# A change to a kernel

A Trainium2 kernel in raw Bass. Each change is traced through the code before it is run; then its result is given, and at the end why.

## The inputs

The reference program's inputs, by name, type and shape:

~~~text
x: float32 [8, 256, 1024]
itok_B_2_6: int32 [8]
itok_B_1_7: int32 [8]
L0_cond_W_gate: float32 [2752, 1024]
L0_cond_W_up: float32 [2752, 1024]
L0_cond_W_down: float32 [1024, 2752]
L0_cond_A_gate: float32 [1, 16, 16, 1024]
L0_cond_B_gate: float32 [1, 16, 2752, 16]
L0_cond_A_up: float32 [1, 16, 16, 1024]
L0_cond_B_up: float32 [1, 16, 2752, 16]
L0_cond_A_down: float32 [1, 16, 16, 2752]
L0_cond_B_down: float32 [1, 16, 1024, 16]
L1_cond_weight: float32 [1024, 1024]
L1_cond_bias: float32 [1024]
L1_cond_lora_a_weights: float32 [8, 16, 1024]
L1_cond_lora_b_weights: float32 [8, 1024, 16]
L1_cond_scaling_factors: float32 [8]
~~~

## The kernel

This version passes the check below. Parts that the changes do not touch are left out, as marked.

~~~python
from contextlib import ExitStack
import concourse.bass as bass
from concourse import mybir
F32 = mybir.dt.float32
F32R = mybir.dt.float32r
ACT = mybir.ActivationFunctionType
ALU = mybir.AluOpType
P = 128
Q = 32
NQ = P // Q
KT = 8
KP = KT // 2
TT = 512
T = 1024
HALVES = 2
RAW = 3
# ... lines 17 to 23 stand in the diff
MOVES = {"P1": "B11", "P2": "B21", "P3": "B22", "P4": "T4", "P5": "T1", "P6": "T2", "P7": "T3"}
PLAIN = 2
REGIONS = ["B11", "B21", "T2", "B22", "T1", "T3", "T4"]
def build(nc, x, l0_index, l1_index, w_gate, w_up, w_down, a_gate, b_gate, a_up, b_up, a_down, b_down,
          w_out, bias_in, a_out, b_out, scale_in, out):
    NB, NS, H = x.shape
    F = w_gate.shape[0]
    R = a_gate.shape[2]
    HQ = H // NQ
    FB = 256
    FULL = F // P
    UNITS = FULL + 1
    ALL = HALVES * UNITS
    HC = P // 2
    BLOCKS = 11
# ... lines 39 to 41 left out
    act_d = nc.dram_tensor("act_scratch", [UNITS, P, HALVES * T], F32, kind="Internal").ap()
    tt_d = nc.dram_tensor("sums_scratch", [4, BLOCKS - 1, P, HALVES * TT], F32, kind="Internal").ap()
    xt_d = nc.dram_tensor("xt_scratch", [KT, P, HALVES * T], F32, kind="Internal").ap()
    with ExitStack() as ctx:
        def sem(name):
            return ctx.enter_context(nc.semaphore(name))
        base = -(-nc.sbuf_base // 64) * 64
        ctx.enter_context(nc.sbuf_tensor("arena", [P, 212832 // 4], F32))
        def at(name, offset, shape, dtype=F32):
            return nc.alloc_sbuf_tensor_at(name, shape, dtype, offset=base + offset)
# ... lines 52 to 62 left out
        p1buf, qbuf, vbuf0, c21buf, s1buf = (at(n, 180224 + 2048 * j, [P, TT]) for j, n in enumerate(
            ("p1buf", "qbuf", "vbuf0", "c21buf", "s1buf")))
        vbuf1 = at("vbuf1", 147456, [P, TT])
        t1buf = at("t1buf", 209632, [P, TT])
        AG = [at(f"AG{p}", 172032 + 4096 * (1 - p), [P, KT, 2, 2, Q], F32R) for p in range(2)]
        Tm = [at("Tm_g", 190464, [96, T], F32R), at("Tm_u", 194560, [96, T], F32R)]
        Bf = [at(f"Bf{j}", 198656 + 2048 * j, [96, 2, 2, P], F32R) for j in range(2)]
# ... lines 70 to 81 stand in the diff
        Wd = at("Wd", 131072, [P, 2, 2, KT, P], F32R)
        act_full = at("act_full", 172032, [P, 2, HALVES * T], F32R)
        act_last = at("act_last", 188416, [P, HALVES * T], F32R)
        stage = [at(f"stage{j}", 114688 + 8192 * j, [P, HALVES * T]) for j in range(2)]
        turned = [at("turned0", 155648, [P, 1024]), at("turned1", 151552, [P, 1024])]
        tw_down = at("tw_down", 114688, [Q, HALVES * T])
        Td = at("Td", 122880, [96, HALVES * T], F32R)
        Bd = [at(f"Bd{p}", 65536 + 4096 * p, [96, KT, P], F32R) for p in range(4)]
# ... lines 90 to 141 left out
            def after(self, name):
                return self.value[name]
# ... lines 144 to 182 left out
        ITEMS = [(U, item, s) for U, s in STAGES for item in USES[s]]
        w_at = {(U, item): n for n, (U, item, _) in enumerate(ITEMS)}
        w_hi, w_lo = sem("w_hi"), sem("w_lo")
        first_full = {"G": sem("first_gate"), "U": sem("first_up")}
# ... lines 187 to 195 left out
        act_stored = [sem(f"act_stored{c}") for c in range(2)]
# ... lines 197 to 201 left out
        t_made, t_stored = ([sem(f"{n}{i + 1}") for i in range(4)] for n in ("t_made", "t_stored"))
# ... lines 203 to 207 left out
        T_OF = {"P2": ("B21", 1, 0), "P1": ("B11", 0, 0), "P3": ("B22", 1, 1), "P7": ("B12", 0, 1)}
        B_STAGES = [(g, name, h) for g in range(2) for name in PRODUCTS for h in range(2)]
        STEPS = GROUP * len(B_STAGES)
        def raw_at_step(q):
# ... lines 212 to 219 left out
                items.append(("D", 8 + (q - 61) // 2, (q - 61) % 2))
            if q in (90, 92):
                items.append(("D", BLOCKS - 1, (q - 90) // 2))
# ... lines 223 to 229 stand in the diff
                h, u = divmod(U, UNITS)
                if u == 0:
                    if h == 1:
                        order += [("x", 1, 6), ("x", 1, 7)]
                    order += [("Ag", h, 1), ("G", U + 1), ("b", h, 0), ("U", U + 1)]
# ... lines 235 to 269 left out
            return 8 if item[0] == "G" and half_tile(item[1]) else 4
# ... lines 271 to 294 left out
        def wait_stage(eng, U, stage):
            eng.wait_ge(pe_a.sem, pe_a.after((U, stage)))
# ... lines 297 to 299 left out
        MOVING = []
# ... lines 301 to 314 left out
        mv_loaded = [sem(f"mv_loaded{j}") for j in range(STAGING)]
        def wait_mv_low(eng, n):
            order = mv_lo_d if mv_by_vector(n) else mv_lo_p
            eng.wait_ge(order.sem, order.after(n))
# ... lines 319 to 358 left out
        T_STAGES = [s for s, (g, name, h) in enumerate(B_STAGES) if name in T_OF]
        tb_added = Order("tb_added", T_STAGES)
# ... lines 361 to 369 left out
        bb = BLOCKS - 1
# ... lines 371 to 376 left out
        pair_of = {s: n % 4 for n, s in enumerate(B_OPEN)}
        before_in_pair = {s: B_OPEN[n - 4] if n >= 4 else None for n, s in enumerate(B_OPEN)}
        T_ORDER = [i for i in RAW_ORDER if i[0] in ("Bd", "Al", "Wo") or i[:2] == ("D", BLOCKS - 1)]
        t_at = {item: n for n, item in enumerate(T_ORDER)}
        MADE = [i for i in T_ORDER if i not in (("Al",), ("Wo", 1))]
        MADE[MADE.index(("Wo", 0)) + 1:MADE.index(("Wo", 0)) + 1] = [("Wo", 1), ("Al",)]
# ... lines 383 to 390 stand in the diff
        td_copied, td_before, td_summed, td_masked, td_hi, td_lo = (sem(n) for n in (
            "td_copied", "td_before", "td_summed", "td_masked", "td_hi", "td_lo"))
# ... lines 393 to 410 left out
        def wait_turned(eng, item):
# ... lines 412 to 420 left out
            elif kind == "b":
                eng.wait_ge(b_turned, BLOCKS * item[1] + item[2] + 1)
# ... lines 423 to 428 left out
            else:
                eng.wait_ge(it_turned, t_at[item] + 1)
# ... lines 431 to 469 left out
        def load_first(eng, kind, w):
            rows = w.rearrange("(g i) m -> i g m", i=Q)
            for c in range(NQ):
                eng.dma_start(raw_first[kind][c * Q:(c + 1) * Q, :].rearrange("i (q m) -> i q m", q=NQ),
                              rows[:, 0:2 * NQ:2, c * HQ:(c + 1) * HQ]).then_inc(first_full[kind], 16)
# ... lines 475 to 480 left out
        def store_out(eng, m, c, qs=range(NQ)):
# ... lines 482 to 490 left out
        def _(eng):
# ... lines 492 to 499 left out
            def turn_tile(item):
                kind, U = item
                if U == 0:
                    eng.wait_ge(first_full[kind], NQ * 16)
# ... lines 504 to 520 left out
                V.transpose(dst[:, :, :].rearrange("p k (q i) -> p k q i", q=NQ),
                            src[:, :].rearrange("p (q k i) -> p k q i", q=NQ, k=KT)).then_inc(done, 1)
# ... lines 523 to 531 left out
            def sums(U, which):
# ... lines 533 to 535 left out
                for i in which:
# ... lines 537 to 543 left out
                    elif i == 2:
# ... lines 545 to 547 left out
                        V.tensor_tensor(s2, s1, a11, ALU.subtract).then_inc(s_ready[1], 1)
                    elif i == 3:
                        V.tensor_tensor(s3, a11, a21, ALU.subtract).then_inc(s_ready[2], 1)
                    else:
                        eng.wait_ge(s_ready[1], seven_half(U))
                        V.tensor_tensor(s4, a12, s2, ALU.subtract).then_inc(s_ready[3], 1)
# ... lines 554 to 562 left out
            def turn_x(item):
                kind, h, n = item
                if kind == "x" and h == 0 and n >= 2:
                    first = n // 2 * 2
                    eng.wait_ge(x_first_full[first], NQ * 16)
# ... lines 568 to 614 left out
            def turn_ag(item):
                _, h, p = item
# ... lines 617 to 623 left out
            def turn_b(item):
                _, h, b = item
# ... lines 626 to 713 left out
            def add_v_third(U):
                vb = vbuf_of(U)
                wait_stage(eng, U, "P5")
# ... lines 717 to 789 left out
                turn_tile(("G", U + 1))
# ... lines 791 to 809 left out
                turn_tile(("G", U + 1))
# ... lines 811 to 835 left out
                turn_tile(("G", U + 1))
# ... lines 837 to 845 left out
            def unit(U):
# ... lines 847 to 854 left out
                turn_tile(("G", U + 1))
# ... lines 856 to 876 left out
                if h == 0 and u == FULL - 1:
                    turn_tile(("G", U + 2))
# ... lines 879 to 884 stand in the diff
            def last_unit(U):
                h = U // UNITS
                second_act(U - 1)
                if h == 0:
# ... lines 889 to 891 left out
                    x_low(1, "B21", 0)
                    turn_ag(("Ag", 1, 0))
# ... lines 894 to 905 stand in the diff
                dst = turned[n % 2]
                if n < 2:
                    eng.wait_ge(sw_lo, still_at[0, "P7", 4] + 1)
# ... lines 909 to 915 stand in the diff
                    V.transpose(dst[:, :], src[:, :]).then_inc(it_turned, 1)
                elif item[0] == "Bd":
                    V.transpose(dst[0:Q, :].rearrange("p (i j) -> p j i", j=Q),
                                src[0:Q, :].rearrange("p (b j r) -> p j b r", b=2, r=R)).then_inc(it_turned, 1)
                elif item[0] == "Al":
                    V.transpose(dst[:, :].rearrange("p (k w i) -> p w k i", k=KT, w=4),
                                src[:, :].rearrange("p (w k i) -> p w k i", k=KT, w=4)).then_inc(it_turned, 1)
                else:
                    V.transpose(dst[:, :].rearrange("p (k q i) -> p k q i", k=KT, q=NQ),
                                src[:, :].rearrange("p (q k i) -> p k q i", q=NQ, k=KT)).then_inc(it_turned, 1)
            def turn_down(bb, e):
                src = take(("D", bb, e))
                if bb < 2:
                    eng.wait_ge(spilled, 4 * 16)
                elif bb < 4:
                    wait_stage(eng, ALL - 1, "C")
                elif bb < 6:
                    wait_w_low(eng, ALL - 1, "S")
                    for i in range(4):
                        eng.wait_ge(s_ready[i], (seven if i > 1 else seven_half)(ALL - 1))
                elif bb == 6:
                    eng.wait_ge(act2_done, ALL)
                    for c in range(2):
                        eng.wait_ge(act_stored[c], 16 * ALL)
                        eng.wait_ge(t_stored[2 + c], 16 * HALVES * (BLOCKS - 1))
                elif bb == 7:
                    wait_stage(eng, ALL - 1, "C")
                    eng.wait_ge(act1_done, ALL)
                else:
                    eng.wait_ge(sw_lo, still_at[0, "P7", bb - len(DW)] + 1)
                    eng.wait_ge(sw_sum.sem, sw_sum.after((0, "P7", bb - len(DW))))
                for c in range(2):
                    last = V.transpose(
                        DW[bb % len(DW)][:, c, :, e * 64:(e + 1) * 64].rearrange("p k (q i) -> p q k i", q=2),
                        src[:, :].rearrange("p (q k c i) -> p c q k i", q=2, k=KT, c=2)[:, c])
                last.then_inc(dw_turned.up((bb, e)), 1)
            def down_sum(item):
# ... lines 953 to 958 left out
                elif name == "P6":
                    eng.wait_ge(sw_lo, still_at[g, "P5", j] + 1)
                    eng.wait_ge(sw_sum.sem, sw_sum.after((g, "P5", j)))
                    V.tensor_tensor(a22, a22, a11, ALU.subtract).then_inc(sw_sum.up(item), 1)
                elif name == "P3":
                    eng.wait_ge(sw_lo, still_at[g, "P2", j] + 1)
                    eng.wait_ge(sw_sum.sem, sw_sum.after((g, "P6", j)))
                    V.tensor_tensor(a12, a12, a22, ALU.subtract).then_inc(sw_sum.up(item), 1)
                else:
                    eng.wait_ge(sw_lo, still_at[g, "P1", j] + 1)
                    eng.wait_ge(sw_sum.sem, sw_sum.after((g, "P6", j)))
                    V.tensor_tensor(a11, a11, a21, ALU.subtract).then_inc(sw_sum.up(item), 1)
# ... lines 971 to 987 left out
            def read_t_bank(s):
# ... lines 989 to 993 left out
                if ("t", h, p) in written:
                    eng.wait_ge(tb_added.sem, tb_added.after(written["t", h, p]))
                    V.tensor_tensor(tacc[:, cols], tacc[:, cols], src, ALU.add).then_inc(tb_added.up(s), 1)
                else:
                    V.tensor_copy(tacc[:, cols], src).then_inc(tb_added.up(s), 1)
                written["t", h, p] = s
            def add_residual(item):
                _, pr, k = item
# ... lines 1002 to 1007 left out
            def down_step(q):
                s, banks = banks_at_step(q) if q >= 0 else (0, ())
                for p in banks:
                    read_bank(s, p)
                    if p == 0 and s in T_STAGES:
                        read_t_bank(s)
                for item in raw_at_step(q):
                    if item[0] == "r":
                        add_residual(item)
                for n in range(len(MOVING)):
                    if mv_step(n) == q and mv_by_vector(n):
                        moving_low(n)
                if 0 <= q < STEPS and B_STAGES[q // GROUP][2] == 0:
                    g, name, _ = B_STAGES[q // GROUP]
                    at_ = still_at[g, name, g * GROUP + q % GROUP] + GROUP
                    if at_ < len(STILL) and STILL[at_] in sw_sum.value:
                        down_sum(STILL[at_])
                for item in raw_at_step(q):
                    if item[0] == "D" and item[1] < BLOCKS - 1:
                        turn_down(*item[1:])
                    elif item[0] != "r":
                        turn_item(item)
                for bb in range(1, BLOCKS):
                    if AD_STEP[bb] == q:
# ... lines 1032 to 1045 stand in the diff
                    for q in range(NQ):
                        groups = (slice(q, q + 5 - q // 2 * 2, 4 - q // 2 * 2) if bb == BLOCKS - 1 else
# ... lines 1048 to 1054 stand in the diff
                src = ps[pair_of[s]]
                eng.wait_ge(pe_b.sem, pe_b.after(s))
                if k == "t":
                    eng.wait_ge(td_before, pr + 1)
                    for p in range(2):
                        one, part = tw_down[:, pr * T:][:, p * TT:(p + 1) * TT], src[:, p * TT:(p + 1) * TT]
# ... lines 1061 to 1068 left out
            def td_mask(pr):
                eng.wait_ge(td_summed, 3 * pr + 2)
                eng.wait_ge(b_added.sem, b_added.after((BLOCKS - 1, "t", pr)))
# ... lines 1072 to 1075 left out
            def last_low(pr):
                cols = slice(pr * T, (pr + 1) * T)
                eng.wait_ge(last_hi, pr + 1)
                V.tensor_tensor(act_last[HC:P, cols], stage[1][0:HC, cols], act_last[0:HC, cols].bitcast(F32),
                                ALU.subtract).then_inc(last_lo, 1)
            def td_first(pr):
                cols = slice(pr * T, (pr + 1) * T)
                eng.wait_ge(td_copied, pr + 1)
                V.tensor_tensor(tw_down[:, cols], tw_down[:, cols], tacc[0:Q, cols], ALU.add).then_inc(td_before, 1)
# ... lines 1085 to 1089 left out
            def x1_low(pr, k):
                eng.wait_ge(x1_hi, pr * KT + k + 1)
                V.tensor_tensor(X1lo[pr][:, k, :], acc[pr][:, k, :],
                                X1hi[pr][k // 4][:, k % 4, :].bitcast(F32), ALU.subtract).then_inc(x1_lo_d, 1)
            def last_block():
                for s in B_CLOSE:
                    _, k, pr = s
                    add_down(s)
                    if (k, pr) == ("t", 0):
# ... lines 1099 to 1104 stand in the diff
                        td_low(1, 0)
                        td_low(1, 1)
                    elif (k, pr) in ((1, 0), (3, 0)):
                        bd_low(2 + k // 2)
                    elif (k, pr) == (0, 1):
                        turn_item(("Wo", 0))
# ... lines 1111 to 1114 left out
            def turn_bo(k):
                src = take(("Lb", k))
                if k == 0:
                    eng.wait_ge(pe_b.sem, pe_b.after((BLOCKS - 1, KT - 1, 1)))
# ... lines 1119 to 1121 left out
            def bo_low(k):
                eng.wait_ge(bo_hi, k + 1)
                V.tensor_tensor(Bo[k % 2][2 * Q:3 * Q, :, :], bo_turned[:, :].rearrange("p (w m) -> p w m", w=4),
                                Bo[k % 2][0:Q, :, :].bitcast(F32), ALU.subtract).then_inc(bo_lo, 1)
# ... lines 1126 to 1139 left out
            def out_first(m):
                k, pr = divmod(m, 2)
                if k == 0:
                    eng.wait_ge(bias_loaded, NQ * 16)
# ... lines 1144 to 1151 left out
            def out_turn(m, c):
                k, pr = divmod(m, 2)
                stores = k // 2 * 2 + pr
                if stores:
                    eng.wait_ge(out_stored[c], stores * (NQ * 16))
# ... lines 1157 to 1169 left out
            def last_out(m):
                k, pr = divmod(m, 2)
                eng.wait_ge(co_before, m + 1)
                for c in range(2):
                    one = co[pr][:, k % 2, c * TT:(c + 1) * TT]
                    eng.wait_ge(out_done, m + 1 + c)
                    V.tensor_tensor(one, one, ps[C_PAIRS[m]][:, c * TT:(c + 1) * TT], ALU.add).then_inc(co_done, 1)
# ... lines 1177 to 1206 left out
            turn_tile(("G", 0))
# ... lines 1208 to 1223 left out
                    unit(U)
                else:
                    last_unit(U)
# ... lines 1227 to 1238 stand in the diff
        @block.sync
        def _(sp):
            l0, l1 = {}, {}
            def batch_indices(table, batches):
                found, rows = ((l0, a_gate.shape[1]), (l1, a_out.shape[0]))[table]
                for b in batches:
                    found[b] = sp.value_load(indices[:, table * NB + b:table * NB + b + 1], min_val=0,
                                             max_val=rows - 1)
            def slot(item):
                n = raw_at[item]
                if n >= RAW:
                    wait_turned(sp, RAW_ORDER[n - RAW])
# ... lines 1251 to 1275 left out
            def load_x(item):
                _, h, n = item
# ... lines 1278 to 1289 left out
            def load_ag(item):
                _, h, p = item
# ... lines 1292 to 1294 left out
            def load_b(item):
                _, h, b = item
# ... lines 1297 to 1303 left out
            def load_down(item):
                _, bb, e = item
# ... lines 1306 to 1332 left out
            def load_bo(item):
                k = item[1]
                buf, filled = slot(item)
                for b in range(NB):
                    src = b_out[bass.ds(l1[b], 1), :, :].rearrange("o (c k i) r -> (o k) i c r", c=NQ, k=KT)[k]
                    sp.dma_start(buf[0:Q, 0:512].rearrange("i (p c b r) -> i p c b r", p=4, c=NQ, b=2)[
                        :, b // 2, :, b % 2, :], src).then_inc(filled, 16)
            def load_ad(bb):
                if bb == 0:
# ... lines 1342 to 1384 stand in the diff
                    elif item[0] == "Bd":
# ... lines 1386 to 1392 stand in the diff
                    load_stage(0)
                    load_stage(1)
            in_steps = [item for q in range(-3, STEPS) for item in raw_at_step(q)]
            for item in RAW_ORDER:
                kind = item[0]
                if kind == "G":
# ... lines 1399 to 1408 left out
                elif item == ("Ag", 0, 0):
                    sp.wait_ge(indices_loaded, 2 * 16)
# ... lines 1411 to 1415 left out
                elif kind == "b":
                    load_b(item)
                    if item == ("b", 0, 3):
                        batch_indices(1, range(NB))
                        for b in range(NB):
                            factor = scale_in.rearrange("(n o) -> n o", o=1)[bass.ds(l1[b], 1), :]
                            sp.dma_start(scale_row[:, b:b + 1], factor.to_broadcast([Q, 1]),
                                         allow_slow_non_contiguous=True).then_inc(scale_loaded, 16)
                elif item in in_steps:
                    continue
                elif kind == "D":
# ... lines 1427 to 1432 stand in the diff
                elif kind == "Bd":
                    load_bd(item)
# ... lines 1435 to 1441 left out
            for c in range(2):
                sp.wait_ge(out_stored[c], KT * NQ * 16)
        @block.scalar
        def _(eng):
# ... lines 1446 to 1455 left out
            def w_high(U, item):
# ... lines 1457 to 1459 left out
                if n >= RING:
                    earlier, _, stage_ = ITEMS[n - RING]
                    wait_stage(eng, earlier, stage_)
# ... lines 1463 to 1470 left out
                src, hi, _ = w_places(U, item)
# ... lines 1472 to 1521 left out
            def store_act(U):
                h, u = divmod(U, UNITS)
                rows = slice(0, HC if half_tile(U) else P)
                for c, (done, buf) in enumerate(((act1_done, c21buf), (act2_done, vbuf_of(U)))):
                    eng.wait_ge(done, U + 1)
                    eng.dma_start(act_d[u, rows, h * T + c * TT:h * T + (c + 1) * TT], buf[rows, :]
                                  ).then_inc(act_stored[c], 16)
            def store_t(U, i):
                h, u = divmod(U, UNITS)
                eng.wait_ge(t_made[i], h * (BLOCKS - 1) + u // 2 + 1)
                eng.dma_start(tt_d[i, u // 2, :, h * TT:(h + 1) * TT], (t1buf, t1buf, vbuf0, c21buf)[i][:, :]
                              ).then_inc(t_stored[i], 16)
# ... lines 1534 to 1537 left out
            def b_high(U):
                u = U % UNITS
                eng.wait_ge(b_turned, U // UNITS * BLOCKS + u // 2 + 1)
                if U >= 2:
                    wait_stage(eng, *last_stage(U - 2))
                for w in range(2):
                    if u == FULL:
                        A.activation(Bf[u % 2][:, w, :, (1 - w) * HC:(2 - w) * HC], zeros[:, :, :], ACT.Copy)
                    for r in range(2):
                        rows = slice(r * Q, (r + 1) * Q)
                        src, home, _ = b_places(u, w, slice(w * Q, (w + 1) * Q), rows, rows)
                        last = A.activation(home, src, ACT.Copy)
                last.then_inc(bf_hi, 1)
            def t_copy(h, p):
                wait_stage(eng, h * UNITS, f"A{p}")
                if h == 1:
                    for c in range(2):
                        eng.wait_ge(act_stored[c], 16 * UNITS)
# ... lines 1556 to 1658 left out
            def last_unit(U):
                h = U // UNITS
                if h == 1:
                    silu_second(U - 1)
                copy_p1(U)
                if h == 0:
# ... lines 1665 to 1680 stand in the diff
                    wait_step(eng, MOVING[n - T_RING][0])
                else:
                    wait_stage(eng, ALL - 2, "P7")
                A.activation(Tr[n % T_RING][:, 0, :], st[n % STAGING][:, :], ACT.Copy).then_inc(mv_hi, 1)
            def still_high(item):
# ... lines 1686 to 1691 left out
                else:
                    wait_stage(eng, ALL - 2, "P4")
# ... lines 1694 to 1708 left out
            def item_high(item):
                eng.wait_ge(it_turned, t_at[item] + 1)
# ... lines 1711 to 1718 left out
                else:
                    eng.wait_ge(pe_b.sem, pe_b.after((BLOCKS - 1, KT - 1, 1)))
                for g in range(2):
                    src, hi, _ = item_places(item, g)
                    A.activation(hi, src, ACT.Copy).then_inc(it_hi.up((item, g)), 1)
            def down_step(q):
# ... lines 1725 to 1731 stand in the diff
                for bb in range(1, BLOCKS):
                    if q == (AD_STEP[bb] + 1 if bb < BLOCKS - 1 else STEPS - 3):
                        ad_high(bb)
                if q == 94:
                    item_high(("D", BLOCKS - 1, 0))
                    item_high(("D", BLOCKS - 1, 1))
                if q in (STEPS - 7, STEPS - 6):
# ... lines 1739 to 1744 stand in the diff
                src = turned[t_at["Bd", p] % 2][0:Q, :].rearrange("p (q k i) -> p q k i", q=NQ, k=KT)
                for r in range(2):
                    last = A.activation(Bd[p][r * Q:(r + 1) * Q, :, :].rearrange("p k (q i) -> p q k i", q=NQ),
                                        src, ACT.Copy)
                last.then_inc(it_hi.up((("Bd", p), 0)), 1)
            def ad_high(bb):
                eng.wait_ge(ad_turned, bb + 1)
                if bb >= GROUP:
                    wait_step(eng, GROUP * B_STAGES.index(((bb - GROUP) // GROUP, "P7", 1)) + bb % GROUP)
                else:
                    wait_stage(eng, ALL - 2, "P4")
                    eng.wait_ge(x_hi.sem, x_hi.after((1, "T4", 1)))
                    eng.wait_ge(x_lo_d.sem, x_lo_d.after((1, "T4", 1)))
# ... lines 1758 to 1764 stand in the diff
                for p in range(2):
                    cols = slice(pr * T + p * TT, pr * T + (p + 1) * TT)
                    eng.wait_ge(td_masked, 2 * pr + p + 1)
# ... lines 1768 to 1770 left out
            def x1_high(pr, k):
                eng.wait_ge(b_added.sem, b_added.after((BLOCKS - 1, k, pr)))
                if pr == 0 and k < 4:
                    wait_step(eng, STEPS - 1)
                elif pr == 0:
                    eng.wait_ge(pe_b.sem, pe_b.after((BLOCKS - 1, "t", 1)))
                else:
                    eng.wait_ge(pe_b.sem, pe_b.after((BLOCKS - 1, KT - 1, 1)))
                A.activation(X1hi[pr][k // 4][:, k % 4, :], acc[pr][:, k, :], ACT.Copy).then_inc(x1_hi, 1)
            def bo_high(k):
# ... lines 1781 to 1783 left out
                else:
                    eng.wait_ge(pe_b.sem, pe_b.after((BLOCKS - 1, KT - 1, 1)))
# ... lines 1786 to 1820 left out
                    last_unit(U)
            silu_second(ALL - 1)
# ... lines 1823 to 1832 stand in the diff
            bd_high(3)
            for k in range(1, 6):
# ... lines 1835 to 1863 left out
            for c in range(2):
                eng.wait_ge(out_stored[c], KT * NQ * 16)
        @block.gpsimd
        def _(eng):
            G = nc.gpsimd
# ... lines 1869 to 1876 left out
            eng.affine_select(out=parity[:, :, 0], in_=parity[:, :, 0], compare_op=ALU.is_ge, fill=0.0,
                              base=R - 1, pattern=[[0, 4]], channel_multiplier=-1).then_inc(pick_set, 1)
            eng.affine_select(out=parity[:, :, 1], in_=parity[:, :, 1], compare_op=ALU.is_ge, fill=0.0,
                              base=-R, pattern=[[0, 4]], channel_multiplier=1).then_inc(pick_set, 1)
            eng.wait_ge(pick_set, 3)
            G.tensor_scalar(pick_half[:, :], pick[:, :], 0.5, None, ALU.mult).then_inc(pick_ready, 1)
            made = [0]
            def w_low(U, item):
# ... lines 1885 to 1889 left out
                G.tensor_tensor(low, src, hi.bitcast(F32), ALU.subtract).then_inc(w_lo, 1)
            def x_low(h, name, kq):
                eng.wait_ge(x_hi.sem, x_hi.after((h, name, kq)))
                G.tensor_tensor(x_home(name, kq, 1), x_source(name, kq), x_home(name, kq, 0).bitcast(F32),
                                ALU.subtract).then_inc(x_lo_p.up((h, name, kq)), 1)
            def ag_low(h, p):
                eng.wait_ge(ag_hi, 2 * h + p + 1)
                G.tensor_tensor(AG[p][:, :, :, 1, :], ts[:, :].rearrange("p (k w r) -> p k w r", k=KT, w=2),
                                AG[p][:, :, :, 0, :].bitcast(F32), ALU.subtract).then_inc(ag_lo, 1)
# ... lines 1899 to 1926 left out
            def still_low(item):
                src, slot = still_places(item)
                eng.wait_ge(sw_hi, still_at[item] + 1)
                G.tensor_tensor(slot[:, 1, :, :], src, slot[:, 0, :, :].bitcast(F32), ALU.subtract
                                ).then_inc(sw_lo, 1)
            def full_low(pr):
                cols = slice(pr * T, (pr + 1) * T)
# ... lines 1934 to 1944 stand in the diff
                for bb in range(1, BLOCKS):
                    if q == (AD_STEP[bb] + 1 if bb < BLOCKS - 1 else STEPS - 3):
                        ad_low(bb)
                if q == 94:
                    item_low(("D", BLOCKS - 1, 0))
                    item_low(("D", BLOCKS - 1, 1))
                if q in (STEPS - 7, STEPS - 6):
                    full_low(q - STEPS + 7)
            def item_low(item):
                for g in range(2):
                    eng.wait_ge(it_hi.sem, it_hi.after((item, g)))
# ... lines 1956 to 1958 left out
            def ad_low(bb):
                eng.wait_ge(ad_hi, bb + 1)
                G.tensor_tensor(Ad[bb % GROUP][:, :, :, 1, :], Ad_turned[:, :, :, :],
                                Ad[bb % GROUP][:, :, :, 0, :].bitcast(F32), ALU.subtract).then_inc(ad_lo, 1)
            def x1_low(pr, k):
                eng.wait_ge(x1_hi, pr * KT + k + 1)
                G.tensor_tensor(X1lo[pr][:, k, :], acc[pr][:, k, :],
                                X1hi[pr][k // 4][:, k % 4, :].bitcast(F32), ALU.subtract).then_inc(x1_lo_p, 1)
# ... lines 1967 to 1985 left out
                    w_low(U + 1, "A11")
                    w_low(U + 1, "A12")
# ... lines 1988 to 1993 stand in the diff
            item_low(("Wo", 1))
            item_low(("Al",))
            for k in range(0, KT, 2):
                x1_low(1, k)
            eng.wait_ge(scale_loaded, NB * 16)
            G.tensor_tensor(pick_scale[:, :], scale_row[:, :], pick[:, :], ALU.mult).then_inc(pick_ready, 1)
# ... lines 2000 to 2002 left out
        def _(eng):
# ... lines 2004 to 2197 left out
            def down_step(q):
                s, j = divmod(q, GROUP)
                g, name, h = B_STAGES[s]
                block_ = g * GROUP + j
                n = mv_at[q, B_USES[name]]
                slot, moving = Sr[j], Tr[n % T_RING]
                eng.wait_ge(sw_lo, still_at[g, name, block_] + 1)
                wait_mv_low(eng, n)
                for p in range(4):
                    if j == 0 and before_in_bank[s, p] is not None:
                        wait_bank_read(eng, *before_in_bank[s, p])
                    elif j == 0 and bank_of(s, p) < 4:
                        eng.wait_ge(silu1_done, ALL - 1)
                        eng.wait_ge(c21_done, seven(ALL - 1))
                        eng.wait_ge(c12_done, seven(ALL - 1))
                        eng.wait_ge(c22d_done, seven(ALL - 1))
                    elif j == 0 and bank_of(s, p) < 6:
                        eng.wait_ge(act1_done, ALL)
                    elif j == 0:
                        eng.wait_ge(v_done, seven_half(ALL - 1))
                    for wl, xl in THREE:
                        last = matmul(bank_b(bank_of(s, p)), slot[:, wl, p, :], moving[:, xl, :],
                                      start=(j == 0 and (wl, xl) == (0, 0)),
                                      stop=(j == GROUP - 1 and (wl, xl) == (1, 0)))
                    if j == GROUP - 1:
                        last.then_inc(pe_s.up(("bank", s, p)), 1)
                if name in T_OF:
                    source, c, p = T_OF[name]
                    n = mv_at[q, source]
                    wait_mv_low(eng, n)
                    eng.wait_ge(ad_lo, block_ + 1)
                    if j == 0 and s == T_STAGES[0]:
                        eng.wait_ge(c22d_done, seven(ALL - 1))
                    elif j == 0:
                        eng.wait_ge(tb_added.sem, tb_added.after(T_STAGES[T_STAGES.index(s) - 1]))
                    for l in range(2):
                        last = matmul(bank_b(7)[0:2 * Q, :],
                                      Ad[block_ % GROUP][:, c, 2 * h + p, :, :].rearrange("p l r -> p (l r)"),
                                      Tr[n % T_RING][:, l, :], start=(j == 0 and l == 0),
                                      stop=(j == GROUP - 1 and l == 1))
                    if j == GROUP - 1:
                        last.then_inc(pe_s.up(("t", s)), 1)
                if j < GROUP - 1:
                    last.then_inc(pe_s.up(("step", q)), 1)
            def open_pair(s):
                earlier = before_in_pair[s]
                if earlier is not None:
                    eng.wait_ge(b_added.sem, b_added.after(earlier))
                else:
                    for n in (2 * pair_of[s], 2 * pair_of[s] + 1):
                        if n < 7:
                            wait_bank_read(eng, *bank_user[n])
                        else:
                            eng.wait_ge(tb_added.sem, tb_added.after(T_STAGES[-1]))
# ... lines 2252 to 2255 left out
            def down_tile(dst, s):
                _, k, pr = s
# ... lines 2258 to 2263 left out
                for wl in range(2):
                    for p in range(2):
                        matmul(dst[:, tok(p)], Wd[:, 1, wl, k, :], act_last[:, pr * T:][:, tok(p)])
# ... lines 2267 to 2273 stand in the diff
                    last = matmul(dst[:, tok(p)], Bd[2 * pr + p][:, k, :], Td[:, pr * T:][:, tok(p)], stop=True)
                last.then_inc(pe_b.up(s), 1)
            def t_down(s):
                bb, _, pr = s
                dst = open_pair(s)
                eng.wait_ge(ad_lo, bb + 1)
# ... lines 2280 to 2290 left out
            def last_block(bb):
# ... lines 2292 to 2294 left out
                for s in B_OPEN:
                    _, k, pr = s
# ... lines 2297 to 2299 left out
                        continue
                    dst = open_pair(s)
# ... lines 2302 to 2311 stand in the diff
                k, pr = divmod(m, 2)
                dst = ps[C_PAIRS[m]]
# ... lines 2314 to 2321 left out
                else:
                    eng.wait_ge(co_done, {3: 1, 5: 2}.get(m, m - 3))
# ... lines 2324 to 2408 left out
~~~

## The check

Each version is built for the chip and then run in the instruction-level simulator with its race detector on. The run must end, and the outputs must be finite and agree with the reference within bounds. A version can fail by a data race, a semaphore race, a deadlock, NaN or inf, wrong values, a read of memory that it has not written, or a refusal by the build. The simulator fills memory that was never written with NaN and refuses most reads of bytes that still belong to an earlier tile.

## Change 1, to the kernel above

~~~diff
--- before.py
+++ after.py
@@ -17,7 +17,7 @@
 RING = 4
 GROUP = 5
 T_RING = 4
-STAGING = 4
+STAGING = 5
 USES = {"P1": ["A11"], "P2": ["A12"], "P3": ["S4"], "P4": ["A22"], "P5": ["S1"], "P6": ["S2"], "P7": ["S3"],
         "N": ["N"], "C": ["S"], "D": [], "A0": [], "A1": [], "E11": [], "E21": [], "E12": [], "E22": [],
         "c1": ["A11"], "c": ["A12"], "d1": ["A21"], "d": ["A22"]}
@@ -70,12 +70,12 @@
         ts = at("ts", 202752, [P, 512])
         tw = at("tw", 180224, [Q, 2, 2, TT])
         acc = [at(f"acc{j}", 32768 * j, [P, KT, T]) for j in range(2)]
-        st = [at(f"st{j}", 65536 + 2048 * j, [P, TT]) for j in range(STAGING)]
+        st = [at(f"st{j}", 65536 + 2048 * j if j < 4 else 209632, [P, TT]) for j in range(STAGING)]
         Tr = [at(f"Tr{j}", 73728 + 4096 * j, [P, 2, TT], F32R) for j in range(T_RING)]
         Sr = [at(f"Sr{j}", 90112 + 4096 * j, [P, 2, 4, P], F32R) for j in range(GROUP)]
         DW = [at(f"DW{j}", o, [P, 2, KT, P]) for j, o in enumerate(
             (114688, 122880, 131072, 139264, 151552, 172032, 180224, 188416))]
-        Ad_raw = at("Ad_raw", 147456, [P, FB])
+        Ad_raw = [at(f"Ad_raw{j}", o, [P, FB]) for j, o in enumerate((147456, 211680))]
         Ad_turned = at("Ad_turned", 147456 + 1024, [P, 2, 4, Q])
         Ad = [at(f"Ad{j}", o, [P, 2, 4, 2, Q], F32R) for j, o in enumerate((110592, 112640, 149504, 204800, 206848))]
         tacc = at("tacc", 196608, [2 * Q, HALVES * T])
@@ -223,7 +223,7 @@
             if q in (96, 98):
                 items.append(("Bd", (q - 96) // 2))
             return items
-        AD_STEP = {1: 3, 2: 5, 3: 7, 4: 9, 5: 68, 6: 70, 7: 72, 8: 74, 9: 76, 10: 100}
+        AD_STEP = {1: 1, 2: 4, 3: 7, 4: 9, 5: 68, 6: 70, 7: 72, 8: 74, 9: 76, 10: 100}
         def raw_order():
             order = [("x", 0, 0), ("x", 0, 1), ("Ag", 0, 0)]
             for U in range(ALL):
@@ -383,8 +383,9 @@
         it_turned = sem("it_turned")
         it_hi = Order("it_hi", [(i, g) for i in MADE for g in range(1 if i[0] == "Bd" else 2)])
         it_lo = Order("it_lo", [i for i in MADE if i[0] != "Bd"])
-        bd_lo = sem("bd_lo")
-        ad_loaded, ad_turned, ad_hi, ad_lo = (sem(n) for n in ("ad_loaded", "ad_turned", "ad_hi", "ad_lo"))
+        bd_lo, bd_lo2 = sem("bd_lo"), sem("bd_lo2")
+        ad_loaded = [sem(f"ad_loaded{j}") for j in range(2)]
+        ad_turned, ad_hi, ad_lo = (sem(n) for n in ("ad_turned", "ad_hi", "ad_lo"))
         stage_loaded = [sem(f"stage_loaded{j}") for j in range(2)]
         full_hi, full_lo = sem("full_hi"), sem("full_lo")
         last_hi, last_lo = sem("last_hi"), sem("last_lo")
@@ -879,6 +880,8 @@
                 if h == 1 and u == FULL - 1:
                     turn_down(0, 0)
                 add_c12(U)
+                if h == 1 and u == FULL - 1:
+                    turn_ad(0)
                 if h == 0 and u == FULL - 1:
                     turn_x(("x", 1, 4))
                     turn_x(("x", 1, 5))
@@ -894,12 +897,10 @@
                     half_tile_first(U)
                 else:
                     turn_down(0, 1)
+                    turn_down(1, 0)
                     half_tile_first(U)
-                    turn_ad(0)
+                    turn_down(1, 1)
                 half_tile_second(U)
-                if h == 1:
-                    turn_down(1, 0)
-                    turn_down(1, 1)
             def turn_item(item):
                 n = t_at[item]
                 src = take(item)
@@ -909,7 +910,7 @@
                 else:
                     earlier = T_ORDER[n - 2]
                     if earlier[0] == "Bd":
-                        eng.wait_ge(bd_lo, earlier[1] + 1)
+                        eng.wait_ge(*((bd_lo, earlier[1] + 1) if earlier[1] < 2 else (bd_lo2, earlier[1] - 1)))
                     else:
                         eng.wait_ge(it_lo.sem, it_lo.after(earlier))
                 if item[0] == "D":
@@ -1032,14 +1033,16 @@
                         turn_ad(bb)
                 if q in (STEPS - 3, STEPS - 2):
                     last_low(q - STEPS + 3)
+                if q == STEPS - 1:
+                    td_first(0)
             def bd_low(p):
                 eng.wait_ge(it_hi.sem, it_hi.after((("Bd", p), 0)))
                 V.tensor_tensor(Bd[p][2 * Q:3 * Q, :, :].rearrange("p k (q i) -> p q k i", q=NQ),
                                 turned[t_at["Bd", p] % 2][0:Q, :].rearrange("p (q k i) -> p q k i", q=NQ, k=KT),
                                 Bd[p][0:Q, :, :].rearrange("p k (q i) -> p q k i", q=NQ).bitcast(F32),
-                                ALU.subtract).then_inc(bd_lo, 1)
+                                ALU.subtract).then_inc(bd_lo2, 1)
             def turn_ad(bb):
-                eng.wait_ge(ad_loaded, (bb + 1) * NB * 16)
+                eng.wait_ge(ad_loaded[bb % 2], (bb // 2 + 1) * NB * 16)
                 if bb > 0:
                     eng.wait_ge(ad_lo, bb)
                 for w in range(4):
@@ -1048,7 +1051,7 @@
                                   slice(2 * q, 2 * q + 2))
                         last = V.transpose(
                             Ad_turned[q * Q:(q + 1) * Q, :, w, :],
-                            Ad_raw[w * Q:(w + 1) * Q, :].rearrange("p (z i) -> p z i", i=Q)[:, groups, :])
+                            Ad_raw[bb % 2][w * Q:(w + 1) * Q, :].rearrange("p (z i) -> p z i", i=Q)[:, groups, :])
                 last.then_inc(ad_turned, 1)
             def add_down(s):
                 bb, k, pr = s
@@ -1099,6 +1102,9 @@
                         td_mask(0)
                         td_low(0, 0)
                         td_low(0, 1)
+                        td_first(1)
+                        for p in range(2, 4):
+                            turn_item(("Bd", p))
                     elif (k, pr) == (5, 0):
                         td_mask(1)
                     elif (k, pr) == (6, 0):
@@ -1227,12 +1233,6 @@
             second_act(ALL - 1)
             for q in range(-3, STEPS + 3):
                 down_step(q)
-            for pr in range(2):
-                td_first(pr)
-            for p in range(2):
-                bd_low(p)
-            for p in range(2, 4):
-                turn_item(("Bd", p))
             last_block()
             out_phase()
             assert consumed[0] == len(RAW_ORDER)
@@ -1342,43 +1342,25 @@
                     sp.wait_ge(act_stored[1], 16 * (ALL - 2))
                     for i in (1, 2):
                         sp.wait_ge(t_made[i], HALVES * (BLOCKS - 1))
-                else:
-                    sp.wait_ge(ad_turned, bb)
+                elif bb > 1:
+                    sp.wait_ge(ad_turned, bb - 1)
                 features = FB if bb < BLOCKS - 1 else P + HC
                 for b in range(NB):
-                    sp.dma_start(Ad_raw[b * R:(b + 1) * R, 0:features],
+                    sp.dma_start(Ad_raw[bb % 2][b * R:(b + 1) * R, 0:features],
                                  a_down[0, bass.ds(l0[b], 1), :, bb * FB:bb * FB + features].rearrange(
-                                     "o r m -> (o r) m")).then_inc(ad_loaded, 16)
+                                     "o r m -> (o r) m")).then_inc(ad_loaded[bb % 2], 16)
             def load_stage(t):
                 sp.wait_ge(sw_lo, still_at[1, "P7", 8 + t] + 1)
                 for c in range(2):
                     sp.wait_ge(act_stored[c], 16 * ALL)
                 rows = P if t == 0 else HC
                 sp.dma_start(stage[t][0:rows, :], act_d[FULL - 1 + t, 0:rows, :]).then_inc(stage_loaded[t], 16)
-            def load_moving(n):
-                _, name, j, h = MOVING[n]
-                if n >= STAGING:
-                    wait_mv_low(sp, n - STAGING)
-                else:
-                    wait_stage(sp, ALL - 2, "P5")
-                if name[0] == "B":
-                    t, c = 2 * j + int(name[1]) - 1, int(name[2]) - 1
-                    sp.wait_ge(act_stored[c], 16 * (h * UNITS + t + 1))
-                    src = act_d[t, :, h * T + c * TT:h * T + (c + 1) * TT]
-                else:
-                    i = int(name[1]) - 1
-                    sp.wait_ge(t_stored[i], 16 * (h * (BLOCKS - 1) + j + 1))
-                    src = tt_d[i, j, :, h * TT:(h + 1) * TT]
-                sp.dma_start(st[n % STAGING][:, :], src).then_inc(mv_loaded[n % STAGING], 16)
             def load_residual(item):
                 _, pr, k = item
                 buf, filled = slot(item)
                 sp.wait_ge(spilled, 4 * 16)
                 sp.dma_start(buf[:, :], xt_d[k, :, pr * T:(pr + 1) * T]).then_inc(filled, 16)
             def down_step(q):
-                for n, moving in enumerate(MOVING):
-                    if moving[0] == q + 6:
-                        load_moving(n)
                 for item in raw_at_step(q + 4):
                     if item[0] == "D":
                         load_down(item)
@@ -1386,7 +1368,7 @@
                         load_bd(item)
                     else:
                         load_residual(item)
-                for bb in range(1, BLOCKS):
+                for bb in range(2, BLOCKS):
                     if AD_STEP[bb] == q + 4:
                         load_ad(bb)
                 if q == STEPS - 11:
@@ -1427,6 +1409,7 @@
                     load_down(item)
                     if item == ("D", 0, 0):
                         load_ad(0)
+                        load_ad(1)
                     elif item == ("D", 1, 1):
                         for q in range(-9, STEPS):
                             down_step(q)
@@ -1665,16 +1648,36 @@
                     silu_second(U - 1)
                     w_high(U + 1, "A11")
                     x_high(1, "B11", 0)
+                else:
+                    for n in range(STAGING - 1):
+                        load_moving(n)
+                    ad_high(0)
                 store_act(U - 1)
+                if h == 1:
+                    down_step(-3)
                 silu_first(U)
                 if h == 0:
                     w_high(U + 1, "A12")
                     x_high(1, "B21", 0)
                     w_high(U + 1, "A21")
                     w_high(U + 1, "A22")
-                else:
-                    ad_high(0)
-                    down_step(-3)
+            def load_moving(n):
+                _, name, j, h = MOVING[n]
+                if n >= STAGING:
+                    wait_mv_low(eng, n - STAGING)
+                elif n < 4:
+                    wait_stage(eng, ALL - 2, "P5")
+                else:
+                    eng.wait_ge(t_stored[1], 16 * HALVES * (BLOCKS - 1))
+                if name[0] == "B":
+                    t, c = 2 * j + int(name[1]) - 1, int(name[2]) - 1
+                    eng.wait_ge(act_stored[c], 16 * (h * UNITS + t + 1))
+                    src = act_d[t, :, h * T + c * TT:h * T + (c + 1) * TT]
+                else:
+                    i = int(name[1]) - 1
+                    eng.wait_ge(t_stored[i], 16 * (h * (BLOCKS - 1) + j + 1))
+                    src = tt_d[i, j, :, h * TT:(h + 1) * TT]
+                eng.dma_start(st[n % STAGING][:, :], src).then_inc(mv_loaded[n % STAGING], 16)
             def moving_high(n):
                 eng.wait_ge(mv_loaded[n % STAGING], 16 * (n // STAGING + 1))
                 if n >= T_RING:
@@ -1725,7 +1728,9 @@
                 for n in range(len(MOVING)):
                     if mv_step(n) == q:
                         moving_high(n)
-                for n in {-3: (0, 1), -1: (2,), 0: (3,), 1: (4,)}.get(q, ()):
+                        if n + STAGING - 1 < len(MOVING):
+                            load_moving(n + STAGING - 1)
+                for n in {-3: (0,), -2: (1,), -1: (2,), 0: (3,), 1: (4,)}.get(q, ()):
                     still_high(STILL[n])
                 if still_for(q - 1) is not None:
                     still_high(still_for(q - 1))
@@ -1739,6 +1744,8 @@
                     full_high(q - STEPS + 7)
                 if q in (STEPS - 5, STEPS - 4):
                     last_high(q - STEPS + 5)
+                if q == STEPS - 3:
+                    td_copy(0)
             def bd_high(p):
                 eng.wait_ge(it_turned, t_at["Bd", p] + 1)
                 wait_step(eng, STEPS - 1)
@@ -1758,7 +1765,7 @@
                 A.activation(Ad[bb % GROUP][:, :, :, 0, :], Ad_turned[:, :, :, :], ACT.Copy).then_inc(ad_hi, 1)
             def td_copy(pr):
                 cols = slice(pr * T, (pr + 1) * T)
-                eng.wait_ge(tb_added.sem, tb_added.after(T_STAGES[-1]))
+                eng.wait_ge(tb_added.sem, tb_added.after(T_STAGES[pr - 2]))
                 eng.wait_ge(full_lo, 2)
                 A.activation(tw_down[:, cols], tacc[Q:2 * Q, cols], ACT.Copy).then_inc(td_copied, 1)
             def td_high(pr):
@@ -1823,10 +1830,9 @@
             store_act(ALL - 1)
             for q in range(-2, STEPS):
                 down_step(q)
-            td_copy(0)
-            td_copy(1)
             bd_high(0)
             bd_high(1)
+            td_copy(1)
             td_high(0)
             bd_high(2)
             x1_high(0, 0)
@@ -1934,11 +1940,17 @@
                 eng.wait_ge(full_hi, pr + 1)
                 G.tensor_tensor(act_full[:, 1, cols], stage[0][:, cols], act_full[:, 0, cols].bitcast(F32),
                                 ALU.subtract).then_inc(full_lo, 1)
+            def bd_low(p):
+                eng.wait_ge(it_hi.sem, it_hi.after((("Bd", p), 0)))
+                G.tensor_tensor(Bd[p][2 * Q:3 * Q, :, :].rearrange("p k (q i) -> p q k i", q=NQ),
+                                turned[t_at["Bd", p] % 2][0:Q, :].rearrange("p (q k i) -> p q k i", q=NQ, k=KT),
+                                Bd[p][0:Q, :, :].rearrange("p k (q i) -> p q k i", q=NQ).bitcast(F32),
+                                ALU.subtract).then_inc(bd_lo, 1)
             def down_step(q):
                 for n in range(len(MOVING)):
                     if mv_step(n) == q and not mv_by_vector(n):
                         moving_low(n)
-                for n in {-3: (0, 1), -1: (2,), 0: (3,), 1: (4,)}.get(q, ()):
+                for n in {-3: (0,), -2: (1,), -1: (2,), 0: (3,), 1: (4,)}.get(q, ()):
                     still_low(STILL[n])
                 if still_for(q - 1) is not None:
                     still_low(still_for(q - 1))
@@ -1988,6 +2000,8 @@
             ad_low(0)
             for q in range(-3, STEPS):
                 down_step(q)
+            bd_low(0)
+            bd_low(1)
             for k in range(KT):
                 x1_low(0, k)
             item_low(("Wo", 0))
@@ -2267,7 +2281,7 @@
             def down_adapter(s):
                 bb, k, pr = s
                 dst = ps[pair_of[s]]
-                eng.wait_ge(bd_lo, 2 * pr + 2)
+                eng.wait_ge((bd_lo, bd_lo2)[pr], 2)
                 for p in range(2):
                     if k == 0:
                         eng.wait_ge(td_lo, 2 * pr + p + 1)
@@ -2302,10 +2316,10 @@
                     down_tile(dst, s)
                     down_half_tile(dst, s)
                     waiting.append(s)
-                    if (k, pr) in ((0, 0), (1, 0)):
+                    if pr == 0 and k < 3:
                         continue
                     down_adapter(waiting.pop(0))
-                    if (k, pr) == (3, 0):
+                    if pr == 0 and k < 5:
                         down_adapter(waiting.pop(0))
                 down_adapter(waiting.pop(0))
             def out_products(m):
~~~

### Trace

1. Hunks in order.
 - `STAGING` 4→5.
 - `st4` goes to 209632, and `Ad_raw` becomes two buffers (147456, 211680).
 - `AD_STEP` 1: 3→1 and 2: 5→4.
 - Semaphores `bd_lo2` and `ad_loaded[2]` are new.
 - Vector: `turn_ad(0)` moves into `unit(ALL-2)`, `turn_down(1,·)` moves around `half_tile_first`, `turn_item` waits on `bd_lo` or `bd_lo2`, `td_first(0)` moves to step STEPS-1, and `td_first(1)` plus the turns of Bd 2 and 3 move into `last_block`.
 - Sync: `load_ad` waits change, `load_moving` leaves, and `load_ad(1)` follows `load_ad(0)`.
 - Scalar: gains `load_moving`, an earlier `ad_high(0)` and `down_step(-3)`, STILL 0/1 split over -3/-2, and `td_copy(0)` at STEPS-3.
 - Pool: gains `bd_low(0)`, `bd_low(1)` and the same STILL split.
 - PE: new wait in `down_adapter`, and the adapters start one tile later.

2. Space. `st4` takes 209632..211680, exactly `t1buf`. `Ad_raw1` is 256*4 = 1024 bytes, 211680..212704, below the arena end 212832. `Ad[4]` ends at 208896. Does a constant sit in 211680..212704? Lines 90 to 141, which place the constants, are left out; no printed buffer overlaps it.

3. Loads of `Ad_raw`. bb=0 waits `act_stored[1] >= 16*(ALL-2)` and `t_made[1]`, `t_made[2]`. bb=1 follows on the same sequencer into fresh bytes. bb=2 waits `ad_turned >= 1`, so bb=0 was transposed out of buffer 0; bb=3 waits 2; bb=10 waits 9. The reader waits `ad_loaded[bb % 2] >= (bb//2+1)*NB*16`: bb=0 and 1 at NB*16, bb=2 at 2*NB*16, bb=10 at 6*NB*16. Could two loads in flight share one semaphore, the case the Trainium skill's DMA page warns of? Load bb starts only after `turn_ad(bb-2)`, which already waited on that semaphore. Closed.

4. `turn_ad(0)` earlier. It writes `Ad_turned` at 148480, inside `vbuf1` (147456..149504). `Ad_raw0` lies in the same buffer and its load already waits for the stores of units up to ALL-3, so `ad_loaded[0]` carries the same order. Can it hang? F = 10*256+192 = 2752, FULL 21, ALL 44. The load needs `store_act(41)` and t_made at 20; the sums of block 9 use activations of unit 41, and the printed sp order puts `load_ad(0)` right after D(0,0), which vector takes just before `add_c12(42)`. The exact place of the sums in the unit is left out; nothing printed makes a cycle.

5. `ad_high(0)` before `store_act(42)` and `silu_first(43)`. It needs `ad_turned >= 1`, P4 of 42 and the T4 halves. Vector reaches `turn_ad(0)` before `last_unit(43)`, so it does not need `silu_first(43)`. `down_step(-3)` then wants P7 of 42 and STILL[0], hence D(0,1). Vector makes D(0,1) ahead of `half_tile_first`, waiting only on the load and `spilled`. No cycle is visible.

6. `turn_down(1,0)` and `(1,1)` write 122880..131072 earlier than before. Was the order given by `half_tile_second`? `bb < 2` gives both DW0 and DW1 only `spilled`, and DW0 is written even in unit 42. Take order stays D00, D01, D10, D11. Other users of 122880 in phase one are in left-out lines; no printed conflict is found.

7. Staging. n=0..3 are loaded in `last_unit`. After `moving_high(n)` comes load n+4, so every n from 4 to the end is loaded once. Load n waits for the low part of n-5: n=5 waits 0, n=9 waits 4. `mv_loaded[n % 5]` is waited at 16*(n//5+1): n=4 → 16, n=9 → 32. The previous high and low reads are over before the overwrite. n=4 reuses `t1buf` and waits `t_stored[1] >= 16*20`; the i=0 store also reads that buffer. The vector wait ordering store 0 before sum 1 is left out, but the one buffer requires it on every block. Scalar's `last_unit` has no later `store_t`, so its own wait does not block one.

8. Does scalar now wait on vector in a ring? At the step of `moving_high(n)` scalar waits for the low of n-1, whose high is already issued. Vector does its `moving_low` after reading banks of earlier steps. Those need stationary slots filled well before, because `still_for(q-1)` refills a slot for step q+4. Closed.

9. `AD_STEP`. `turn_ad(1)` at 1 needs `ad_lo >= 1`, which Pool makes before its step loop. `turn_ad(2)` at 4 needs `ad_high(1)` at scalar step 2 and the sp load at q=0, which waits only `ad_turned >= 1`. `turn_ad(3)` at 7 needs `ad_high(2)` at 5. Closed.

10. STILL split: both Scalar and Pool take 0,1,2,3,4 in order, so `sw_hi` and `sw_lo` counts hold; STILL[1] is made at -2, in time for PE step 1.

11. End of the steps, STEPS = 28*5 = 140. `td_copy(0)` at 137 waits `T_STAGES[-2]`. Stages come with h=0 then h=1, so that is the last h=0 one, and `tacc` columns 0..1023 are final. It writes 114688.., over `stage0`; `full_lo >= 2` comes from step 134. `td_first(0)` at 139 waits `td_copied`, which orders its read after the vector adds. `td_copy(1)` waits `T_STAGES[-1]`. Stage 27's reads at vector steps 140..142 touch only h=1 columns. Closed.

12. Bd chain. Pool `bd_low(0)`, `(1)` raise `bd_lo` to 2; vector `bd_low(2)`, `(3)` raise `bd_lo2` to 2. Bd2's turn waits `bd_lo >= 1`, Bd3's 2, Wo0's `bd_lo2 >= 1`. PE waits 2 on each for its pr. Two sems avoid mixed engines on one count. Scalar runs `bd_high(0)`, `(1)`, `td_copy(1)`, `td_high(0)`, `bd_high(2)`: vector's `td_low(0,·)` needs `td_high(0)`, and only then are Bd2 and Bd3 turned, which `bd_high(2)` needs. No cycle. Pool's operands are SBUF; inputs start at partition 0 and the output at 64. The Trainium skill's GPSIMD page gives each core its own 16 partitions and does not state whether a shifted output start is allowed for `tensor_tensor`; a refusal is possible but not shown.

13. PE adapters. Waiting grows to (0,0),(1,0),(2,0); at (3,0) two pop, at (4,0) two pop, then lag one. Pairs number four, and open n waits for the add of open n-4. If B_OPEN starts t0,t1: (2,0) waits t0, (3,0) waits t1, (4,0) waits (0,0), whose adapter was issued at (3,0); (5,0) waits (1,0), also done; (6,0) waits (2,0), issued at (4,0). If instead t1 stood between (0,0) and (3,0), (3,0) would wait for (0,0) before its adapter: a deadlock. The definition of B_OPEN is left out. t1's add needs `td_first(1)`, which precedes it if it follows t0 in B_CLOSE.

14. Weighing. No fault is proved. Open places: B_OPEN's order (deadlock), the bytes at 211680 (race), and Pool's shifted output. The riskiest new access is `st4` over `t1buf`, closed against the stores by `eng.wait_ge(t_stored[1], 16 * HALVES * (BLOCKS - 1))`. The counts all follow the moved work, so the forecast is a pass, with a hang as the main alternative.

Verdict before the run: it passes the check (chance of passing: 66 in 100).

### Result

The version passed the check. It also gave the right result on a Trainium2 chip.

## Why change 1 passed

A near version failed with a semaphore race:

~~~text
SemaphoreRace: DVE (I-2941) waits for semaphore $183 ad_loaded >= 128, which can be met by SP (I-5863) (incremented it to 16), SP (I-5864) (incremented it to 32), SP (I-5865) (incremented it to 48), SP (I-5866) (incremented it to 64), SP (I-5867) (incremented it to 80), SP (I-5868) (incremented it to 96), SP (I-5869) (incremented it to 112), SP (I-5870) (incremented it to 128) and also by SP (I-5875) (incremented it to 144), SP (I-5880) (incremented it to 160), SP (I-5885) (incremented it to 176), SP (I-5890) (incremented it to 192), SP (I-5895) (incremented it to 208), SP (I-5900) (incremented it to 224), SP (I-5905) (incremented it to 240), SP (I-5910) (incremented it to 256): on hardware  [cut]
~~~

From that version to this one:

~~~diff
--- before.py
+++ after.py
@@ -385,5 +385,6 @@
         it_lo = Order("it_lo", [i for i in MADE if i[0] != "Bd"])
         bd_lo, bd_lo2 = sem("bd_lo"), sem("bd_lo2")
-        ad_loaded, ad_turned, ad_hi, ad_lo = (sem(n) for n in ("ad_loaded", "ad_turned", "ad_hi", "ad_lo"))
+        ad_loaded = [sem(f"ad_loaded{j}") for j in range(2)]
+        ad_turned, ad_hi, ad_lo = (sem(n) for n in ("ad_turned", "ad_hi", "ad_lo"))
         stage_loaded = [sem(f"stage_loaded{j}") for j in range(2)]
         full_hi, full_lo = sem("full_hi"), sem("full_lo")
@@ -1042,5 +1043,5 @@
                                 ALU.subtract).then_inc(bd_lo2, 1)
             def turn_ad(bb):
-                eng.wait_ge(ad_loaded, (bb + 1) * NB * 16)
+                eng.wait_ge(ad_loaded[bb % 2], (bb // 2 + 1) * NB * 16)
                 if bb > 0:
                     eng.wait_ge(ad_lo, bb)
@@ -1348,5 +1349,5 @@
                     sp.dma_start(Ad_raw[bb % 2][b * R:(b + 1) * R, 0:features],
                                  a_down[0, bass.ds(l0[b], 1), :, bb * FB:bb * FB + features].rearrange(
-                                     "o r m -> (o r) m")).then_inc(ad_loaded, 16)
+                                     "o r m -> (o r) m")).then_inc(ad_loaded[bb % 2], 16)
             def load_stage(t):
                 sp.wait_ge(sw_lo, still_at[1, "P7", 8 + t] + 1)
~~~

The place most easily broken is the pair of adapter loads. `load_ad(1)` now follows `load_ad(0)` at once, and its only wait in the old form, `sp.wait_ge(ad_turned, bb)`, is replaced by `elif bb > 1`. Both loads, eight DMAs each, can therefore be in flight before `turn_ad(0)` waits.

The near version counted them on one `ad_loaded`. Its message says the wait for 128 (8 × 16, block 0) can be met by the eight increments up to 128 and also by the next eight, 144 to 256. These are block 1's, because sync issues `load_ad(1)` right after `load_ad(0)` and each block makes eight increments. Vector could then transpose block 0 before it had fully landed.

The passing version gives each buffer its own count: `.then_inc(ad_loaded[bb % 2], 16)`, awaited by `eng.wait_ge(ad_loaded[bb % 2], (bb // 2 + 1) * NB * 16)`. Within one count, load bb starts only after `sp.wait_ge(ad_turned, bb - 1)`. That value is reached when `turn_ad(bb - 2)` has finished, and it had already awaited the whole earlier load.

The message shows the ambiguous wait, and the Trainium skill's DMA page gives the deciding rule: one semaphore per in-flight slot, because a later DMA's early completions can fill the count.

The trace in hindsight. Step 3 decided it: it asked whether two loads in flight share a semaphore and closed that with the `ad_turned` wait. Step 14 nevertheless named `st4` over `t1buf` as the riskiest access.

The pass settles three doubts: the bytes at 211680, Pool's output starting at partition 64 in `bd_low` (accepted by the build, right on the chip), and `B_OPEN`, whose order does not lead to the deadlock of step 13.

Steps resting on left-out lines or a guess include 2 (constants), 4 (place of the sums), 6 (other users of DW1's bytes), 7 (store 0 before sum 1), 8 (`still_for`), 11 (`tacc` columns, bank-read steps), 12 (the turn order around `Wo`) and 13.

To carry over. When a DMA load gets a second buffer, its next load is issued before the first is awaited, and a wait is for the first load alone, check that each buffer has its own completion semaphore and that each reload waits for the reader that awaited the previous load on it.
